# A change to a kernel

A Trainium2 kernel in raw Bass. Each change is traced through the code before it is run; then its result is given, and at the end why.

## The inputs

From the reference program:

~~~python
kernel_name = 'mk_adaln_ffn_d1_seqx_r4_f9f5dc'
~~~

The reference program's inputs, by name, type and shape:

~~~text
x: float32 [64, 64, 1024]
itok_B_8_3872: int32 [64]
L0_cond_log_dt: float32 [64]
L0_cond_C: float32 [64, 64, 2]
L0_cond_log_A_real: float32 [64, 64]
L0_cond_A_imag: float32 [64, 64]
L0_cond_D: float32 [64]
L0_ffn_gate_w: float32 [1024, 8]
L0_ffn_up_w: float32 [1024, 2048]
L0_ffn_down_w: float32 [2048, 1024]
L0_ffn_fc1_w: float32 [1024, 512]
L0_ffn_fc2_w: float32 [512, 1024]
L0_ffn_expert_w: float32 [512, 512]
L0_ffn_ln_gamma: float32 [1024]
L0_ffn_ln_beta: float32 [1024]
~~~

## The kernel

This version passes the check below. Parts that the changes do not touch are left out, as marked.

~~~python
import math
from contextlib import ExitStack
import concourse.bass as bass
from concourse import mybir
F32 = mybir.dt.float32
F16 = mybir.dt.float16
BF16 = mybir.dt.bfloat16
I32 = mybir.dt.int32
I16 = mybir.dt.int16
U8 = mybir.dt.uint8
ALU = mybir.AluOpType
ACT = mybir.ActivationFunctionType
AX = mybir.AxisListType
P = 128
B, H, L = 64, 64, 1024
N = 64
INT, LAT, NE = 2048, 512, 8
KT = L // P
CI = INT // P
CL = LAT // P
NC = CI + CL
PAIRS = H // 2
TILES = PAIRS // 2
LN_EPS = 1e-5
R = 32
KPAD = P + L
FC2_0, W1_0, UP_0, DN_0 = 0, CL, CL + 4, CL + 4 + 2 * KT
PIECES = DN_0 + CI
MAGIC = 1.5 * 2.0 ** 23
TWO_PI = 6.2831850
EXP_MASK = 0x7F800000
TINY = 2.0 ** -40
class Chain:
    def __init__(self, eng, sem):
        self.eng, self.sem, self.count, self.turn, self.per = eng, sem, 0, 0, 0
    def loop(self, turn, per):
        self.start, self.turn, self.per = self.count, turn, per
    def end_loop(self, turns):
        assert self.count - self.start == self.per
        self.count, self.turn = self.start + self.per * turns, 0
    def link(self, ins):
        ins.then_inc(self.sem, 1)
        self.count += 1
        self.eng.wait_ge(self.sem, self.count + self.turn * self.per)
def build(nc, x, itok, log_dt, C, log_A_real, A_imag, D, gate_w, up_w, down_w, fc1_w, fc2_w, expert_w,
          ln_gamma, ln_beta, out):
    k_dram = nc.dram_tensor("k_padded", (2, H, KPAD), F16)
    hid_dram = nc.dram_tensor("hidden_pairs", (PAIRS, P, 2, KT, P), F16)
    relu_dram = nc.dram_tensor("relu_scales", (PAIRS, P), BF16)
    with ExitStack() as top:
        def sb(name, shape, dt, stack=top):
            return stack.enter_context(nc.sbuf_tensor(name, shape, dt))
        W = sb("weights", [P, PIECES + 1, 2 * L], F16)
        gate = sb("gate", [P, KT, 2 * NE], F16)
# ... lines 55 to 59 left out
        scales = sb("scales", [P, 8], F32)
        s_up, s_w1, s_gate, s_down, s_fc2 = (scales[:, k:k + 1] for k in range(5))
# ... lines 62 to 64 left out
        with ExitStack() as both:
            x_mask = sb("x_mask", [P, L], BF16, both)
            mask = sb("mask", [P, KT, B], U8, both)
            prepare(nc, W, raw, gate, id16, ones16, x0, x_mask, mask, pair_scale, s_up, s_w1, s_gate, s_fc2, k_dram,
                    x, itok, log_dt, C, log_A_real, A_imag, D, gate_w, up_w, down_w, fc1_w, fc2_w, expert_w)
            conv(nc, W, raw, gate, id16, ones16, x0, x_mask, mask, pair_scale, rho, energy, scales, k_dram, hid_dram,
                 x, down_w)
        ffn(nc, W, raw, gate, id16, rho, energy, scales, hid_dram, relu_dram, x, ln_gamma, ln_beta, out)
def start_at_one(eng, *sems):
    for s in sems:
        eng.sem_inc(s, 1)
def first(t):
    return isinstance(t, int) and t == 0
def power_scale(dve, link, dst, src, target):
    link(dve.tensor_scalar(dst, src, TINY, None, ALU.max))
    link(dve.tensor_scalar(dst.bitcast(I32), dst.bitcast(I32), EXP_MASK, None, ALU.bitwise_and))
    link(dve.reciprocal(dst, dst))
    link(dve.tensor_scalar(dst, dst, target, None, ALU.mult))
def root_power(dve, link, dst, src, least):
    link(dve.tensor_scalar(dst, src, least, None, ALU.max))
    link(dve.tensor_scalar(dst.bitcast(I32), dst.bitcast(I32), EXP_MASK, None, ALU.bitwise_and))
    link(dve.tensor_scalar(dst.bitcast(I32), dst.bitcast(I32), 0.5, 127.0 * 2.0 ** 22, ALU.mult, ALU.add))
    link(dve.tensor_scalar(dst.bitcast(I32), dst.bitcast(I32), EXP_MASK, None, ALU.bitwise_and))
def norm_scale(dve, link, dst, src, target, least=TINY ** 2):
    root_power(dve, link, dst, src, least)
    link(dve.reciprocal(dst, dst))
# ... lines 91 to 94 left out
def prepare(nc, W, raw, gate, id16, ones16, x0, x_mask, mask, pair_scale, s_up, s_w1, s_gate, s_fc2, k_dram,
            x, itok, log_dt, C, log_A_real, A_imag, D, gate_w, up_w, down_w, fc1_w, fc2_w, expert_w):
    with ExitStack() as ctx:
        def sb(name, shape, dt):
            return ctx.enter_context(nc.sbuf_tensor(name, shape, dt))
        def psum(name, shape, dt=F32):
            return ctx.enter_context(nc.psum_tensor(name, shape, dt))
        def sem(name):
            return ctx.enter_context(nc.semaphore(name))
# ... lines 104 to 111 left out
        big = [sb(f"table{k}", [P, H, R], F32) for k in range(5)]
        id32, ones32 = (W[:, S0 + 14, 2 * LAT + P * k:2 * LAT + P * (k + 2)].bitcast(F32) for k in (1, 3))
        half = sb("half", [P, 1], F32)
        time_row = big[1][:, :, :].rearrange("p h r -> p (h r)")[:, 0:L // 2].bitcast(I16)
        position = big[2][:, 0:P * 4 // R, :].rearrange("p h r -> p (h r)").bitcast(I32).rearrange("p (k b) -> p k b", b=B)
        len_row = big[3][:, 0:B // R, :].rearrange("p h r -> p (h r)").bitcast(I32)
# ... lines 118 to 120 left out
        def cut(n):
            nxt[0] += n
            return small[0:H, nxt[0] - n:nxt[0]]
        logs, C_sb, aim = cut(N + 1), cut(2 * N), cut(N)
        t0, t1, t2, ex, q, p2 = (cut(N + 1) for _ in range(6))
        alpha, w_im, turns, fhalf, sin_w, sin_h = (cut(N) for _ in range(6))
        e_re, e_im, inv, f_re, f_im, s_re, s_im, u0, u1 = (cut(N) for _ in range(9))
        z_rows = cut(4 * P).rearrange("p (z s) -> p z s", z=4)
        kf = big[1][0:R, :, :]
        abs_sum = big[2][0:R, :, 0]
        k_sc = big[3][0:R, :, :]
        k_hi = big[4][0:R, :, :].bitcast(F16)[:, :, 0:R]
        k_lo = big[4][0:R, :, :].bitcast(F16)[:, :, R:2 * R]
# ... lines 134 to 139 left out
        sk = nxt_g[:, 192:256]
        bound = nxt_g[:, 256:260]
        d_row = nxt_g[0:1, 320:320 + H]
        count = nxt_g[:, 384:384 + R]
        z_cols = small[:, nxt[0] + 512:nxt[0] + 512 + 4 * H].rearrange("p (z h) -> p z h", z=4)
# ... lines 145 to 147 left out
        misc = psum("misc", [P, 512])
        z_ps, gate_ps = misc[:, 0:4 * H].rearrange("p (z h) -> p z h", z=4), misc[:, 256:320]
        fc2_ps, sk_ps = misc[:, 320:321], misc[:, 384:448]
        fc1_in, expert_in, cond_in, gate_in, fc2_in = map(sem, ("fc1_in", "expert_in", "cond_in", "gate_in", "fc2_in"))
        up_in = [sem(f"up_in{k}") for k in range(4)]
        consts, consts_a = sem("consts"), sem("consts_a")
        dve_c = sem("dve_chain")
        sines_asked, sines_done, z_ready, z_turned = map(sem, ("sines_asked", "sines_done", "z_ready", "z_turned"))
        ring_full, ring_free = sem("ring_full"), sem("ring_free")
        w1_sq_ready, w1_sq_used, w1_summed = map(sem, ("w1_sq_ready", "w1_sq_used", "w1_summed"))
        up_sq_ready, up_sq_used = sem("up_sq_ready"), sem("up_sq_used")
# ... lines 159 to 168 stand in the diff
            sp.dma_start(logs[:, 0:N], log_A_real).then_inc(cond_in, 16)
            sp.dma_start(logs[:, N:N + 1], log_dt.rearrange("(h o) -> h o", o=1)).then_inc(cond_in, 16)
            sp.dma_start(C_sb, C.rearrange("h n c -> h (n c)")).then_inc(cond_in, 16)
            sp.dma_start(aim, A_imag).then_inc(cond_in, 16)
            sp.dma_start(d_row, D.rearrange("(o h) -> o h", o=1)).then_inc(cond_in, 16)
            for j in range(2):
                sp.dma_start(len_i[j * B:j * B + B, :], itok.rearrange("(b o) -> b o", o=1)).then_inc(len_in, 16)
            sp.dma_start(len_row, itok.rearrange("(o b) -> o b", o=1).to_broadcast([P, B])).then_inc(len_in, 16)
            sp.dma_start(fc1_sb, fc1_w.rearrange("(c p) m -> p c m", p=P)).then_inc(fc1_in, 16)
            sp.dma_start(expert_sb, expert_w.rearrange("(c p) m -> p c m", p=P)).then_inc(expert_in, 16)
            sp.dma_start(raw(FC2_0 + 1, CL), fc2_w.rearrange("(c p) m -> p c m", p=P)).then_inc(fc2_in, 16)
# ... lines 180 to 187 left out
            for part in range(2):
                sp.dma_start(k_dram.ap()[part, :, 0:P], kpad0[0:H, :]).then_inc(k_out, 16)
            sp.wait_ge(k_split, 2)
            for part, k in enumerate((k_hi, k_lo)):
                sp.dma_start(bass.AP(k_dram, part * H * KPAD + P, [[R, R], [KPAD, H], [1, R]]), k).then_inc(k_out, 16)
# ... lines 193 to 195 left out
        def _(pool):
            pool.memset(id32, 0.0).then_inc(consts, 1)
            pool.wait_ge(consts, 1)
            pool.affine_select(out=id32, in_=id32, compare_op=ALU.not_equal, fill=1.0, base=0,
                               pattern=[[-1, P]], channel_multiplier=1).then_inc(consts, 1)
            pool.memset(ones32, 1.0).then_inc(consts, 1)
            pool.memset(ones16[:, :], 1.0).then_inc(consts, 1)
            pool.wait_ge(consts, 2)
            pool.tensor_copy(id16[:, :], id32).then_inc(consts, 1)
            pool.iota(count, pattern=[[1, R]], base=0, channel_multiplier=0,
                      allow_small_or_imprecise_dtypes=True).then_inc(consts_a, 1)
            pool.memset(kpad0, 0.0).then_inc(pad_ready, 1)
# ... lines 208 to 224 stand in the diff
            def up_square(j):
                if j % 4 == 0:
                    act.wait_ge(up_in[j // 4], 16)
                if j >= 2:
                    act.wait_ge(up_sq_used, j - 1)
                act.activation(up_sq[:, j % 2, :], raw(UP_0 + 1 + j)[:, 0, :], ACT.Square).then_inc(up_sq_ready, 1)
            def w1_chunk(k):
                u = 8 + k
                act.wait_ge(ring_full, u + 1)
                if k >= 2:
                    act.wait_ge(w1_sq_used, k - 1)
                act.activation(w1_sq[:, k % 2, :], ring[:, u % 2, :], ACT.Square).then_inc(w1_sq_ready, 1)
# ... lines 237 to 263 stand in the diff
        def _(pe):
            pe.wait_ge(consts, 5)
            pe.wait_ge(fc1_in, 16)
            for u in range(8):
                if u >= 2:
                    pe.wait_ge(ring_free, u - 1)
                for k in range(4):
                    c = u % 2 * 4 + k
                    ins = pe.transpose(ring[:, u % 2, k * P:k * P + P], fc1_sb[:, c, u // 2 * P:u // 2 * P + P], id32)
                ins.then_inc(ring_full, 1)
            pe.wait_ge(expert_in, 16)
            pe.wait_ge(ring_free, 8)
            def w1_colsum(k):
                pe.wait_ge(w1_sq_ready, k + 1)
                pe.matmul(w1_sum[:, :], ones16[:, :], w1_sq[:, k % 2, :], start=(k == 0),
                          stop=(k == KT - 1)).then_inc(w1_sq_used, 1)
            def up_colsum(j):
                pe.wait_ge(up_sq_ready, j + 1)
                for k in range(2):
                    ins = pe.matmul(up_sum[:, j % 2 * 2 + k, :], ones16[:, :], up_sq[:, j % 2, k * 512:k * 512 + 512],
                                    start=(j < 2), stop=(j >= 2 * KT - 2))
                ins.then_inc(up_sq_used, 1)
            def colsums(k):
                w1_colsum(k)
                up_colsum(k)
            for k in range(KT):
                u = 8 + k
                pe.wait_ge(ring_free, u - 1)
                for c in range(CL):
# ... lines 293 to 299 stand in the diff
                    ins.then_inc(z_turned, 1)
# ... lines 301 to 308 stand in the diff
                pe.wait_ge(ring_free, u - 1)
                for k in range(16):
                    h = 16 * g + k
# ... lines 312 to 323 stand in the diff
            chain = Chain(dve, dve_c)
            link = chain.link
            def expm1_parts(v, n):
                a, b, c, qq, pp = t0[:, 0:n], t1[:, 0:n], t2[:, 0:n], q[:, 0:n], p2[:, 0:n]
                link(dve.tensor_scalar(a, v, 1.0 / math.log(2.0), MAGIC, ALU.mult, ALU.add))
                link(dve.tensor_scalar(a, a, MAGIC, None, ALU.subtract))
                link(dve.scalar_tensor_tensor(out=b, in0=a, scalar=-0.693359375, in1=v, op0=ALU.mult, op1=ALU.add))
                link(dve.scalar_tensor_tensor(out=b, in0=a, scalar=2.12194440e-4, in1=b, op0=ALU.mult, op1=ALU.add))
                link(dve.tensor_scalar(qq, b, 1.0 / math.factorial(8), None, ALU.mult))
                for k in range(7, 0, -1):
                    link(dve.scalar_tensor_tensor(out=qq, in0=qq, scalar=1.0 / math.factorial(k), in1=b,
                                                  op0=ALU.add, op1=ALU.mult))
                link(dve.tensor_scalar(a, a, -126.0, 127.0, ALU.max, ALU.min))
                link(dve.tensor_scalar(pp.bitcast(I32), a, 127.0, 2.0 ** 23, ALU.add, ALU.mult))
                link(dve.tensor_tensor(c, pp, qq, ALU.mult))
                return c, pp
            def tt(o, a, b, op):
                link(dve.tensor_tensor(o, a, b, op))
            def to_fraction(o, a, k):
                link(dve.tensor_scalar(k, a, MAGIC, MAGIC, ALU.add, ALU.subtract))
                tt(o, a, k, ALU.subtract)
            dve.wait_ge(cond_in, 80)
            c, pp = expm1_parts(logs, N + 1)
            tt(ex, c, pp, ALU.add)
# ... lines 348 to 351 left out
            to_fraction(turns, u0, u1)
            link(dve.tensor_scalar(u0, w_im, 1.0 / (4.0 * math.pi), None, ALU.mult))
            link(dve.tensor_scalar(u1, u0, MAGIC, MAGIC, ALU.add, ALU.subtract))
            dve.tensor_tensor(fhalf, u0, u1, ALU.subtract).then_inc(sines_asked, 1)
            c, pp = expm1_parts(alpha, N)
            link(dve.scalar_tensor_tensor(out=s_re, in0=pp, scalar=-1.0, in1=c, op0=ALU.add, op1=ALU.add))
            tt(s_im, c, pp, ALU.add)
# ... lines 359 to 362 left out
            link(dve.tensor_tensor(mask[:, :, :], position, len_row.unsqueeze(1).to_broadcast([P, KT, B]),
                                   ALU.is_lt))
            dve.sem_inc(masks_ready, 1)
            dve.wait_ge(sines_done, 2)
            tt(e_im, s_im, sin_w, ALU.mult)
            tt(u0, s_im, sin_h, ALU.mult)
            tt(u0, u0, sin_h, ALU.mult)
            link(dve.scalar_tensor_tensor(out=e_re, in0=u0, scalar=-2.0, in1=s_re, op0=ALU.mult, op1=ALU.add))
            tt(u0, ea, ea, ALU.mult)
            tt(u1, aim, aim, ALU.mult)
            tt(u0, u0, u1, ALU.add)
            link(dve.reciprocal(inv, u0))
            tt(u0, e_im, aim, ALU.mult)
            tt(u1, e_re, ea, ALU.mult)
            tt(u0, u0, u1, ALU.subtract)
            tt(f_re, u0, inv, ALU.mult)
            tt(u0, e_re, aim, ALU.mult)
            tt(u1, e_im, ea, ALU.mult)
            tt(u0, u0, u1, ALU.add)
            link(dve.scalar_tensor_tensor(out=f_im, in0=u0, scalar=-1.0, in1=inv, op0=ALU.mult, op1=ALU.mult))
            cc = C_sb.rearrange("p (n c) -> p n c", c=2)
            tt(u0, f_re, cc[:, :, 0], ALU.mult)
            tt(u1, f_im, cc[:, :, 1], ALU.mult)
            tt(s_re, u0, u1, ALU.subtract)
            tt(u0, f_im, cc[:, :, 0], ALU.mult)
            tt(u1, f_re, cc[:, :, 1], ALU.mult)
            tt(s_im, u0, u1, ALU.add)
            for z, (a, fa, b, fb) in enumerate(((alpha, 1.0, alpha, 1.0), (turns, 1.0, turns, 1.0),
                                                (s_re, 2.0, s_im, -2.0), (s_im, -2.0, s_re, -2.0))):
                link(dve.tensor_scalar(z_rows[:, z, 0:N], a, fa, None, ALU.mult))
                link(dve.tensor_scalar(z_rows[:, z, N:2 * N], b, fb, None, ALU.mult))
            dve.memset(half[0:N, :], 0.25).then_inc(z_ready, 1)
# ... lines 395 to 432 stand in the diff
            gate_in_sb = gate_raw.rearrange("p k e -> p (k e)")
            dve.tensor_tensor(gate_sq, gate_in_sb, gate_in_sb, ALU.mult).then_inc(sums_in, 1)
            dve.wait_ge(fc2_in, 16)
            dve.tensor_reduce(fc2_max, raw(FC2_0 + 1, CL), AX.XY, ALU.max, apply_absolute_value=True).then_inc(sums_in, 1)
            dve.wait_ge(ring_free, 20)
            link(dve.tensor_tensor(kf[0:1, :, 0], kf[0:1, :, 0], d_row, ALU.add))
            dve.tensor_reduce(abs_sum, kf, AX.X, ALU.add, apply_absolute_value=True).then_inc(sums_in, 1)
            dve.wait_ge(sums_out, 2)
            power_scale(dve, link, sk, sk_ps, 2.0 ** 14)
            dve.tensor_tensor(k_sc, kf, sk[0:R, :].unsqueeze(2).to_broadcast([R, H, R]), ALU.mult).then_inc(k_scaled, 1)
            sk2 = sk.rearrange("p (t j) -> p t j", j=2)
# ... lines 444 to 446 left out
            power_scale(dve, link, s_fc2, fc2_ps, 2.0 ** 14)
            dve.wait_ge(w1_sq_used, KT)
# ... lines 449 to 451 left out
            dve.tensor_tensor(k_lo, k_sc, k_hi, ALU.subtract).then_inc(k_split, 1)
            norm_scale(dve, link, s_w1, bound[:, 1:2], 2.0 ** 14)
            link(dve.tensor_reduce(gate_sum, gate_ps.rearrange("p (k e) -> p e k", e=NE), AX.X, ALU.add))
            link(dve.tensor_reduce(gate_hl, gate_sum, AX.X, ALU.max))
            norm_scale(dve, link, s_gate, gate_hl, 2.0 ** 14)
            dve.sem_inc(gate_scaled, 1)
            dve.wait_ge(up_sq_used, 2 * KT)
            link(dve.tensor_reduce(bound[:, 2:3], up_sum[:, :, :], AX.XY, ALU.max))
            norm_scale(dve, link, s_up, bound[:, 2:3], 2.0 ** 14)
            dve.wait_ge(gate_hi, 1)
            link(dve.scalar_tensor_tensor(out=gate[:, :, NE:2 * NE], in0=gate_raw, scalar=s_gate, in1=gate[:, :, 0:NE],
                                          op0=ALU.mult, op1=ALU.subtract))
# ... lines 464 to 469 stand in the diff
    with ExitStack() as ctx:
        def sb(name, shape, dt):
            return ctx.enter_context(nc.sbuf_tensor(name, shape, dt))
        def psum(name, shape, dt=F32):
            return ctx.enter_context(nc.psum_tensor(name, shape, dt))
        def sem(name):
            return ctx.enter_context(nc.semaphore(name))
        xn = sb("xn", [P, 2, L], F32)
        x_hl = sb("x_hl", [P, 2, KT, P], F16)
        uT = sb("uT", [P, 2, 2, KT, P], F16)
        slab = sb("slab", [P, 2, 2, L], F16)
        hid32 = sb("hid32", [P, 2, KT, B], F32)
        hid = sb("hid", [P, 2, 2, KT, P], F16)
# ... lines 483 to 486 left out
        turned = [psum(f"turned{k}", [P, KT, P], F16) for k in range(2)]
        conv_ps = [psum(f"conv_ps{j}", [P, KT, B]) for j in range(2)]
        gram_diag = psum("gram_diag", [P, 512])[:, 0:P]
        squares = psum("squares", [P, L])
# ... lines 491 to 505 left out
        def backwards(part):
            return bass.AP(x_hl, part * L + P - 1, [[2 * L, P], [P, KT], [-1, P]])
        def chunks(rows):
            return rows.rearrange("p (k m) -> p k m", k=KT)
# ... lines 510 to 522 left out
        def _(sp):
            def load_x(t, b):
                load_x_pair(sp, x, xn[:, b, :], t, x_in[b])
            def load_slab(t, j):
                src = bass.AP(k_dram, (2 * t + j) * KPAD + 1, [[1, P], [H * KPAD, 2], [1, L]])
# ... lines 528 to 532 left out
            def step(t, b, more=True):
                if more:
                    sp.wait_ge(x_lo, t + 1)
                    load_x(t + 2, b)
# ... lines 537 to 541 left out
            for b in range(2):
                sp.sem_inc(stored[b], 16)
            load_slab(0, 0)
            load_slab(0, 1)
            load_x(1, 1)
            load_x(2, 0)
            sp.wait_ge(x_lo, 2)
            load_x(3, 1)
# ... lines 550 to 570 left out
        def _(pool):
# ... lines 572 to 575 left out
            def low_half(t, b, j):
                pool.wait_ge(hid_hi, 2 * t + j + 1)
                cols = hid[:, b, :, :, j * B:j * B + B]
                pool.tensor_tensor(cols[:, 1], hid32[:, j, :, :], cols[:, 0], ALU.subtract).then_inc(hid_lo, 1)
# ... lines 580 to 593 left out
        def _(act):
            def x_high(t, b):
# ... lines 596 to 598 left out
                act.activation(backwards(0), chunks(rows(t, b)), ACT.Copy, scale=tau[:, b:b + 1]).then_inc(x_hi, 1)
            def piece_high(p, scale):
                act.wait_ge(piece_lo, 1 + p)
                act.activation(W[:, bass.ds(p, 1), 0:L], W[:, bass.ds(p + 1, 1), :].bitcast(F32), ACT.Copy,
                               scale=scale).then_inc(piece_hi, 1)
# ... lines 604 to 614 left out
            for lo, hi, scale, n in PHASES:
                if lo == 5:
                    act.wait_ge(down_in, 16 * (CI - EARLY))
                for i in loop(act, lo, hi):
                    for b in range(2):
# ... lines 620 to 626 left out
                        piece_high(pieces(t, n)[0], scale)
# ... lines 628 to 633 left out
                        if n == 2:
                            piece_high(pieces(t, n)[1], scale)
            for b in range(2):
                t = PAIRS + b
                piece_high(UP_0 + t - 2, s_down)
# ... lines 639 to 643 left out
        def _(pe):
            def turn(t):
# ... lines 646 to 648 left out
                for k in range(2):
                    for c in range(KT):
                        ins = pe.transpose(turned[k][:, c, :], x_hl[:, k, c, :], id16[:, :])
                ins.then_inc(x_turned, 1)
            def gram(t, b):
                pe.wait_ge(hid_hi, 2 * t + 2)
                pe.wait_ge(gram_used, 1 + t)
                for c in range(KT):
                    ins = pe.matmul(gram_ps, hid[:, b, 0, c, :], hid[:, b, 0, c, :], start=(c == 0), stop=(c == KT - 1))
                ins.then_inc(gram_done, 1)
            def convolve(t, b, before=True):
                pe.wait_ge(u_ready, 2 * t + 2)
                for j in range(2):
# ... lines 662 to 664 left out
                    for d in range(KT):
                        for ks, ku in ((0, 0), (0, 1), (1, 0)):
                            c0 = d * P
                            ins = pe.matmul(conv_ps[j][:, d:KT, :], slab[:, j, ks, c0:c0 + P],
                                            uT[:, b, ku, 0:KT - d, j * B:j * B + B],
                                            start=(d == ks == ku == 0), stop=(d == KT - 1 and ks == 1))
# ... lines 671 to 689 left out
        def _(dve):
# ... lines 691 to 699 left out
            def x_low(t, b):
                dve.wait_ge(x_hi, t + 1)
                dve.scalar_tensor_tensor(out=backwards(1), in0=chunks(rows(t, b)), scalar=tau[:, b:b + 1],
                                         in1=backwards(0), op0=ALU.mult, op1=ALU.subtract).then_inc(x_lo, 1)
# ... lines 704 to 709 left out
            def token_energy(t):
                dve.wait_ge(gram_done, 1 + t + 1)
                link(dve.tensor_tensor(gram_diag, gram_ps, id16[:, :], ALU.mult))
                dve.tensor_reduce(energy[:, bass.ds(t, 1)], gram_diag, AX.X, ALU.add).then_inc(gram_used, 1)
            def piece_low(p, scale):
                dve.wait_ge(piece_hi, p + 1)
                dve.scalar_tensor_tensor(out=W[:, bass.ds(p, 1), L:2 * L], in0=W[:, bass.ds(p + 1, 1), :].bitcast(F32),
                                         scalar=scale, in1=W[:, bass.ds(p, 1), 0:L], op0=ALU.mult,
                                         op1=ALU.subtract).then_inc(piece_lo, 1)
            def step(t, b, scale, n, last=False, scale_down=False):
# ... lines 720 to 722 left out
                if scale_down:
                    dve.wait_ge(down_summed, 1)
                    norm_scale(dve, link, s_down, sum_ps, 2.0 ** 14)
                    dve.sem_inc(down_scaled, 1)
                piece_low(pieces(t, n)[0], scale)
# ... lines 728 to 730 left out
                if n == 2:
                    piece_low(pieces(t, n)[1], scale)
# ... lines 733 to 737 left out
            for lo, hi, scale, n in PHASES:
                if lo == SQUARED:
                    dve.wait_ge(piece_squared, CI)
                    dve.tensor_reduce(down_row[:, :], down_sq[:, :], AX.X, ALU.max).then_inc(rows_squared, 1)
                if hi == PAIRS // 2:
                    hi -= 1
                for i in loop(dve, lo, hi):
                    if hi - lo > 1:
                        chain.loop(i - lo, 2 * 6)
                    for b in range(2):
                        step(2 * i + b, b, scale, n, scale_down=first_down(lo, b))
                if hi - lo > 1:
# ... lines 750 to 762 stand in the diff
    with ExitStack() as ctx:
        def sb(name, shape, dt):
            return ctx.enter_context(nc.sbuf_tensor(name, shape, dt))
        def psum(name, shape, dt=F32):
            return ctx.enter_context(nc.psum_tensor(name, shape, dt))
        def sem(name):
            return ctx.enter_context(nc.semaphore(name))
        hid = sb("hid_tile", [P, 2, 2, 2, KT, P], F16)
        h_hl = sb("h_hl", [P, HR, 2, TT], F16)
        r_buf = sb("r_buf", [P, 2, TT], F32)
        h32 = sb("h32", [P, 2, TT], F32)
        route = sb("route", [P, TT], F32)
        gamma = sb("gamma", [P, L], F32)
        beta = sb("beta", [P, L], F32)
        z = raw(PIECES)[:, 0, :].rearrange("p (b m) -> p b m", b=2)
        ones32 = sb("ones_f", [P, P], F32)
        xr = sb("xr", [P, 2, L], F32)
        theta = rho[:, :]
        k_route = energy[:, :]
        relu_scale = sb("relu_scale", [P, TT], BF16)
        tmp = sb("tmp", [P, 4], F32)
        g_lo, logits, top = (sb(name, [P, 2, NE], F32)[:, :, :] for name in ("g_lo", "logits", "top"))
        s_tok = sb("s_tok", [P, 2], F32)
        diag = route[:, :].rearrange("p (s m) -> p s m", s=2)
        stats = sb("stats", [P, 2, 6], F32)
        mv = sb("mv", [P, 2], F32)
        ln = sb("ln", [P, 6], F32)
        acc = psum("acc", [P, 2, 2, 512])
        up_ps = psum("up_ps", [P, 3, 512])
        route_bank = psum("route_bank", [P, 512])
        gate_ps = route_bank[:, 0:4 * NE].rearrange("p (s e) -> p s e", s=2)
        route_ps = route_bank[:, TT:2 * TT].rearrange("p (s m) -> p s m", s=2)
        nu_ps = up_ps[0:PAIRS, 2, TT:TT + P]
        nu, nu_rows = z[:, 0, 0:PAIRS], z[0:PAIRS, 0, 64:128].bitcast(BF16)
        nu16, id_bf = z[:, 0, 128:144].bitcast(BF16), z[:, 0, 192:256].bitcast(BF16)
# ... lines 798 to 800 left out
        ln_in, dve_c, consts = sem("ln_in"), sem("dve_chain3"), sem("consts3")
# ... lines 802 to 818 left out
        def _(sp):
            def load_hid(T, b):
                for s in range(2):
                    sp.dma_start(hid[:, b, s, :, :, :].rearrange("p a k m -> p (a k m)"),
                                 hid_dram.ap()[bass.ds(2 * T + s, 1), :, :, :, :].rearrange("o p a k m -> p (o a k m)")
                                 ).then_inc(hid_in[b], 16)
            def load_x(T):
                for s in range(2):
                    if not first(T):
                        sp.wait_ge(out_stored[s], 32 * T)
                    for j in range(2):
                        sp.dma_start(xr[j * B:j * B + B, s, :],
                                     x[:, bass.ds(4 * T + 2 * s + j, 1), :].rearrange("b o l -> (b o) l")
                                     ).then_inc(xr_in[s], 16)
            def load_relu_scale(T):
                sp.wait_ge(up_free, 1 + T * NC - CL)
                sp.dma_start(relu_scale[:, :], bass.AP(relu_dram, T * TT, [[0, P], [1, TT]])).then_inc(relu_scale_in, 16)
            def store_out(T):
                for s in range(2):
                    sp.wait_ge(z_added, 1 + 4 * T + 2 * s + 2)
                    for j in range(2):
# ... lines 840 to 851 stand in the diff
                    T = 2 * i + b
                    sp.wait_ge(up_done, (T - 1) * NC)
                    load_hid(T, b)
                    store_out(T - 2)
                    load_x(T - 1)
                    load_relu_scale(T)
            store_out(TILES - 2)
            load_x(TILES - 1)
            store_out(TILES - 1)
            for s in range(2):
                sp.wait_ge(out_stored[s], 32 * TILES)
        @block.gpsimd
        def _(pool):
            def low_half(T, c):
# ... lines 866 to 868 left out
                pool.tensor_tensor(h_hl[:, c % HR, 1, :], h32[:, c % 2, :], h_hl[:, c % HR, 0, :],
                                   ALU.subtract).then_inc(h_lo, 1)
            pool.memset(ones32[:, :], 1.0).then_inc(consts, 1)
            pool.wait_ge(ln_in, 32)
            def gamma_half(T, s):
                for k in range(2):
                    pool.wait_ge(z_done, 1 + 4 * T + 2 * s + k + 1)
                    pool.tensor_tensor(z[:, k, :], z[:, k, :], gamma[:, k * 512:k * 512 + 512],
                                       ALU.mult).then_inc(z_scaled, 1)
            def tile(T, more):
                for c in range(2, NC):
                    low_half(T, c)
                    if c in (9, 11):
                        s = (c - 9) // 2
                        pool.wait_ge(xr_in[s], 32 * T + 32)
                        pool.tensor_tensor(xr[:, s, :], xr[:, s, :], beta[:, :], ALU.add).then_inc(xb_done, 1)
                for s in range(2):
                    gamma_half(T, s)
                    if more:
                        low_half(T + 1, s)
            low_half(0, 0)
            low_half(0, 1)
# ... lines 891 to 898 stand in the diff
                act.wait_ge(up_free, 1 + n + 1)
                if c < CI:
                    if c >= 2:
                        act.wait_ge(h_lo, n - 1)
                    act.activation(h32[:, c % 2, :], r_buf[:, c % 2, :], ACT.Square).then_inc(squared, 1)
                act.wait_ge(down_done, 1 + T * NC + max(c + 1 - HR, 0))
                if c < CI:
                    act.activation(h_hl[:, c % HR, 0, :], r_buf[:, c % 2, :], ACT.Square).then_inc(h_hi, 1)
                else:
                    act.activation(h_hl[:, c % HR, 0, :], h32[:, c % 2, :], ACT.Copy).then_inc(h_hi, 1)
            def root(T, s):
                act.wait_ge(root_asked, 2 * T + s + 1)
                act.activation(ln[:, 1:2], ln[:, 0:1], ACT.Sqrt).then_inc(root_done, 1)
            def norm(T, s):
                act.wait_ge(norm_ready, 2 * T + s + 1)
                for k in range(2):
                    act.wait_ge(z_added, 1 + 4 * T + (k + 1) * s)
                    act.activation(z[:, k, :], acc[:, s, k, :], ACT.Identity, bias=ln[:, 5:6],
                                   scale=ln[:, 4:5]).then_inc(z_done, 1)
            def tile(T, more):
                for c in range(1, NC):
                    split(T, c)
                root(T, 0)
                norm(T, 0)
                root(T, 1)
# ... lines 924 to 929 left out
        def _(pe):
# ... lines 931 to 934 left out
            def up(T, c, b):
                pe.wait_ge(up_free, 1 + T * NC + max(c - 2, 0))
                for k in range(KT):
                    if c < CI:
                        piece, col = UP_0 + 2 * k + c // 8, c % 8 * P
                    else:
                        piece, col = W1_0 + k // 2, k % 2 * LAT + (c - CI) * P
                    stat = [W[:, piece, a * L + col:a * L + col + P] for a in range(2)]
                    mov = [hid[:, b, :, a, k, :] for a in range(2)]
                    ins = three(slot_of(c), stat, mov, k == 0, k == KT - 1)
                ins.then_inc(up_done, 1)
            def down(T, c):
                pe.wait_ge(h_lo, T * NC + c + 1)
                piece = DN_0 + c if c < CI else FC2_0 + c - CI
                for s in range(2):
                    for k in range(2):
                        stat = [h_hl[:, c % HR, a, s * P:s * P + P] for a in range(2)]
                        mov = [W[:, piece, a * L + k * 512:a * L + k * 512 + 512] for a in range(2)]
# ... lines 953 to 956 left out
            def gate_logits(T, b):
                pe.wait_ge(diag_ready, 1 + T)
                for s in range(2):
                    for k in range(KT):
                        for a in ((0, 1) if k == 0 else (1, 0)):
                            w = NE if a else 2 * NE
                            ins = pe.matmul(gate_ps[:, s, 0:w], hid[:, b, s, a, k, :], gate[:, k, 0:w],
                                            start=(k == a == 0), stop=(k == KT - 1 and a == 0), skip_group_check=bool(a))
# ... lines 965 to 981 left out
                            ins.then_inc(route_done, 1)
                        if c == LAG:
                            pe.wait_ge(z_done, 1 + 4 * T)
                        if c >= LAG:
                            down(T, c - LAG)
                    for c in range(NC - LAG, NC):
                        down(T, c)
        @block.vector
        def _(dve):
            chain = Chain(dve, dve_c)
            link = chain.link
# ... lines 993 to 1009 stand in the diff
            dve.tensor_copy(nu16, nu).then_inc(nu_ready, 1)
            dve.wait_ge(nu_turned, 1)
            dve.tensor_copy(nu_rows, nu_ps).then_inc(nu_copied, 1)
            tt(theta, theta, nu, ALU.mult)
            tt(theta, theta, theta, ALU.mult)
            for factor in (s_up, s_down, s_up):
                link(dve.tensor_scalar(theta, theta, factor, 2.0 ** 62, ALU.mult, ALU.min))
            link(dve.scalar_tensor_tensor(out=theta, in0=theta, scalar=LN_EPS, in1=theta,
                                          op0=ALU.mult, op1=ALU.mult))
            tt(k_route, nu, nu, ALU.mult)
            link(dve.tensor_scalar(k_route, k_route, q, None, ALU.mult))
            def carry_wait():
                dve.tensor_copy(tmp[0:1, 3:4], tmp[0:1, 2:3])
            def route_weights(T):
                dve.wait_ge(gate_done, T + 1)
                link(dve.tensor_copy(g_lo, gate_ps[:, :, NE:2 * NE]))
                tt(logits, gate_ps[:, :, 0:NE], g_lo, ALU.add)
                carry_wait()
                dve.max(top[:, 0, :], logits[:, 0, :])
                link(dve.max(top[:, 1, :], logits[:, 1, :]))
                tt(s_tok[:, :], top[:, :, 0], top[:, :, 1], ALU.add)
                for s in range(2):
                    link(dve.tensor_scalar(diag[:, s, :], id16[:, :], s_tok[:, s:s + 1], k_route[:, bass.ds(2 * T + s, 1)],
                                           ALU.mult, ALU.mult))
                dve.sem_inc(diag_ready, 1)
            def evacuate(T, c):
                n = T * NC + c
# ... lines 1037 to 1042 left out
            def layernorm(T, s):
# ... lines 1044 to 1051 left out
                dve.tensor_tensor(ln[:, 0:1], mv[:, 1:2], theta[:, bass.ds(2 * T + s, 1)], ALU.add).then_inc(root_asked, 1)
                dve.wait_ge(root_done, 2 * T + s + 1)
                link(dve.reciprocal(ln[:, 2:3], ln[:, 1:2]))
                link(dve.scalar_tensor_tensor(out=ln[:, 3:4], in0=ln[:, 0:1], scalar=ln[:, 2:3], in1=ln[:, 2:3],
                                              op0=ALU.mult, op1=ALU.mult))
                link(dve.tensor_scalar(ln[:, 3:4], ln[:, 3:4], -0.5, 1.5, ALU.mult, ALU.add))
                dve.wait_ge(z_done, 1 + 4 * T + 2 * s)
                tt(ln[:, 4:5], ln[:, 2:3], ln[:, 3:4], ALU.mult)
                dve.scalar_tensor_tensor(out=ln[:, 5:6], in0=mv[:, 0:1], scalar=-1.0, in1=ln[:, 4:5],
                                         op0=ALU.mult, op1=ALU.mult).then_inc(norm_ready, 1)
            def add_z(T, s):
                for k in range(2):
# ... lines 1064 to 1068 left out
                    dve.tensor_tensor(cols, cols, z[:, k, :], ALU.add).then_inc(z_added, 1)
# ... lines 1070 to 1100 left out
def kernel(**inputs):
# ... lines 1102 to 1110 left out
    args.append(nc.dram_tensor("out_0", (B, H, L), F32, kind="ExternalOutput").ap())
# ... lines 1112 to 1114 left out
~~~

## The check

Each version is built for the chip and then run in the instruction-level simulator with its race detector on. The run must end, and the outputs must be finite and agree with the reference within bounds. A version can fail by a data race, a semaphore race, a deadlock, NaN or inf, wrong values, a read of memory that it has not written, or a refusal by the build. The simulator fills memory that was never written with NaN and refuses most reads of bytes that still belong to an earlier tile.

## Change 1, to the kernel above

~~~diff
--- before.py
+++ after.py
@@ -159,10 +159,15 @@
         table_asked, table_done, tables = map(sem, ("table_asked", "table_done", "tables"))
         sums_in, sums_out, k_ready, k_scaled, k_split, k_out = map(
             sem, ("sums_in", "sums_out", "k_ready", "k_scaled", "k_split", "k_out"))
+        decay_ready, decay_asked = sem("decay_ready"), sem("decay_asked")
         gate_scaled, gate_hi = sem("gate_scaled"), sem("gate_hi")
         pad_ready, down_in = sem("pad_ready"), sem("down_early")
         len_in, iotas, masks_ready, x_masked = map(sem, ("len_in", "iotas", "masks_ready", "x_masked0"))
         x_in = sem("x_in")
+        def wide(col):
+            return col.unsqueeze(2).to_broadcast([P, H, R])
+        def steps(row):
+            return row.unsqueeze(1).to_broadcast([P, H, R])
         block = ctx.enter_context(nc.Block())
         @block.sync
         def _(sp):
@@ -208,17 +213,21 @@
             pool.iota(time_row, pattern=[[1, L]], base=0, channel_multiplier=0).then_inc(iotas, 1)
             pool.iota(position, pattern=[[P, KT], [0, B]], base=0, channel_multiplier=1).then_inc(iotas, 1)
             pool.wait_ge(masks_ready, 1)
+            pool.wait_ge(decay_ready, 1)
+            pool.tensor_tensor(big[1][:, :, :], wide(z_cols[:, 0, :]), steps(count), ALU.mult).then_inc(decay_asked, 1)
             pool.wait_ge(x_in, 32)
             pool.tensor_tensor(x0, x0, x_mask[:, :], ALU.mult).then_inc(x_masked, 1)
+            pool.wait_ge(table_done, 4)
+            pool.tensor_tensor(big[0][:, :, :], big[0][:, :, :], big[1][:, :, :], ALU.mult).then_inc(tables, 1)
         @block.scalar
         def _(act):
+            act.wait_ge(sines_asked, 1)
+            act.activation(sin_w, turns, ACT.Sin, scale=TWO_PI).then_inc(sines_done, 1)
+            act.activation(sin_h, fhalf, ACT.Sin, scale=TWO_PI).then_inc(sines_done, 1)
             for u in range(8):
                 act.wait_ge(ring_full, u + 1)
                 act.activation(fc1T[:, u // 2, u % 2 * 512:u % 2 * 512 + 512], ring[:, u % 2, :],
                                ACT.Copy).then_inc(ring_free, 1)
-            act.wait_ge(sines_asked, 1)
-            act.activation(sin_w, turns, ACT.Sin, scale=TWO_PI).then_inc(sines_done, 1)
-            act.activation(sin_h, fhalf, ACT.Sin, scale=TWO_PI).then_inc(sines_done, 1)
             def table(n, func, t, scale=1.0):
                 act.wait_ge(table_asked, n)
                 act.activation(t[:, :, :], t[:, :, :], func, scale=scale).then_inc(table_done, 1)
@@ -237,27 +246,29 @@
                 act.activation(raw(W1_0 + 1 + k // 2)[:, 0, k % 2 * 512:k % 2 * 512 + 512], ring[:, u % 2, :],
                                ACT.Copy).then_inc(ring_free, 1)
                 up_square(k)
-            for k in range(5):
+            for k in range(4):
                 w1_chunk(k)
             table(1, ACT.Sin, big[0], TWO_PI)
+            w1_chunk(4)
+            table(2, ACT.Sin, big[3], TWO_PI)
             w1_chunk(5)
+            table(3, ACT.Sin, big[4], TWO_PI)
+            act.wait_ge(decay_asked, 1)
+            act.activation(big[1][:, :, :], big[1][:, :, :], ACT.Exp).then_inc(table_done, 1)
+            table(4, ACT.Exp, big[2])
             w1_chunk(6)
-            table(3, ACT.Sin, big[3], TWO_PI)
             w1_chunk(7)
-            table(4, ACT.Sin, big[4], TWO_PI)
-            table(2, ACT.Exp, big[1])
-            table(5, ACT.Exp, big[2])
-            for j in range(KT, KT + 4):
-                up_square(j)
             for g in range(4):
                 u = 16 + g
                 act.wait_ge(ring_full, u + 1)
                 act.activation(kf[:, 16 * g:16 * g + 16, :], ring[0:R, u % 2, :].rearrange("p (h r) -> p h r", r=R),
                                ACT.Copy).then_inc(ring_free, 1)
-            for j in range(KT + 4, 2 * KT):
+            for j in range(KT, 2 * KT - 2):
                 up_square(j)
             act.wait_ge(k_scaled, 1)
             act.activation(k_hi, k_sc, ACT.Copy).then_inc(k_split, 1)
+            for j in range(2 * KT - 2, 2 * KT):
+                up_square(j)
             act.wait_ge(gate_scaled, 1)
             act.activation(gate[:, :, 0:NE], gate_raw, ACT.Copy, scale=s_gate).then_inc(gate_hi, 1)
         @block.tensor
@@ -293,7 +304,7 @@
                     ins = pe.matmul(ring[:, u % 2, :], fc1T[:, c, k * P:k * P + P], expert_sb[:, c, :],
                                     start=(c == 0), stop=(c == CL - 1))
                 ins.then_inc(ring_full, 1)
-                if k == 1:
+                if k == 0:
                     pe.wait_ge(z_ready, 1)
                     for z in range(4):
                         ins = pe.transpose(z_ps[:, z, :], z_rows[:, z, :], id32[0:H, 0:H])
@@ -301,8 +312,6 @@
                 if k:
                     colsums(k - 1)
             colsums(KT - 1)
-            for j in range(KT, KT + 4):
-                up_colsum(j)
             pe.wait_ge(tables, 2)
             for g in range(4):
                 u = 16 + g
@@ -312,12 +321,14 @@
                     ins = pe.matmul(ring[0:R, u % 2, k * R:k * R + R], big[3][:, h, :], big[0][:, h, :],
                                     start=True, stop=True)
                 ins.then_inc(ring_full, 1)
+            for j in range(KT, KT + 2):
+                up_colsum(j)
             pe.wait_ge(sums_in, 2)
             pe.matmul(fc2_ps, ones32, fc2_max, start=True, stop=True)
             pe.matmul(gate_ps, ones32, gate_sq, start=True, stop=True).then_inc(sums_out, 1)
             pe.wait_ge(sums_in, 3)
             pe.matmul(sk_ps, ones32[0:R, :], abs_sum, start=True, stop=True).then_inc(sums_out, 1)
-            for j in range(KT + 4, 2 * KT):
+            for j in range(KT + 2, 2 * KT):
                 up_colsum(j)
         @block.vector
         def _(dve):
@@ -395,38 +406,31 @@
             link(dve.memset(half[N:P, :], 0.0))
             dve.wait_ge(z_turned, 1)
             link(dve.tensor_copy(z_cols, z_ps))
+            dve.sem_inc(decay_ready, 1)
             dve.wait_ge(consts_a, 1)
-            def wide(col):
-                return col.unsqueeze(2).to_broadcast([P, H, R])
-            def steps(row):
-                return row.unsqueeze(1).to_broadcast([P, H, R])
             t_alpha, t_turns, p1, pq = (z_cols[:, z, :] for z in range(4))
             b0, b1, b2, b3, b4 = (b_[:, :, :] for b_ in big)
             tt(b0, wide(t_turns), steps(count), ALU.mult)
             link(dve.tensor_scalar(b0, b0, half[:, 0:1], None, ALU.add))
-            link(dve.tensor_scalar(b1, b0, MAGIC, MAGIC, ALU.add, ALU.subtract))
-            dve.tensor_tensor(b0, b0, b1, ALU.subtract).then_inc(table_asked, 1)
-            dve.wait_ge(table_asked, 1)
-            dve.tensor_tensor(b1, wide(t_alpha), steps(count), ALU.mult).then_inc(table_asked, 1)
+            link(dve.tensor_scalar(b3, b0, MAGIC, MAGIC, ALU.add, ALU.subtract))
+            dve.tensor_tensor(b0, b0, b3, ALU.subtract).then_inc(table_asked, 1)
             link(dve.tensor_scalar(t_turns, t_turns, float(R), None, ALU.mult))
             link(dve.tensor_scalar(b2[:, :, 0], t_turns, MAGIC, MAGIC, ALU.add, ALU.subtract))
             tt(t_turns, t_turns, b2[:, :, 0], ALU.subtract)
-            link(dve.tensor_scalar(t_alpha, t_alpha, float(R), None, ALU.mult))
+            link(dve.tensor_scalar(sk, t_alpha, float(R), None, ALU.mult))
             tt(b2, wide(t_turns), steps(count), ALU.mult)
             link(dve.tensor_scalar(b3, b2, MAGIC, MAGIC, ALU.add, ALU.subtract))
             dve.tensor_tensor(b3, b2, b3, ALU.subtract).then_inc(table_asked, 1)
-            dve.wait_ge(table_asked, 3)
+            dve.wait_ge(table_asked, 2)
             link(dve.tensor_scalar(b2, b2, 0.25, None, ALU.add))
             link(dve.tensor_scalar(b4, b2, MAGIC, MAGIC, ALU.add, ALU.subtract))
             dve.tensor_tensor(b4, b2, b4, ALU.subtract).then_inc(table_asked, 1)
-            dve.wait_ge(table_asked, 4)
-            dve.tensor_tensor(b2, wide(t_alpha), steps(count), ALU.mult).then_inc(table_asked, 1)
+            dve.wait_ge(table_asked, 3)
+            dve.tensor_tensor(b2, wide(sk), steps(count), ALU.mult).then_inc(table_asked, 1)
             dve.wait_ge(table_done, 3)
             tt(b3, b3, wide(pq), ALU.mult)
             tt(b4, b4, wide(p1), ALU.mult)
             tt(b3, b3, b4, ALU.add)
-            dve.wait_ge(table_done, 4)
-            dve.tensor_tensor(b0, b0, b1, ALU.mult).then_inc(tables, 1)
             dve.wait_ge(table_done, 5)
             dve.tensor_tensor(b3, b3, b2, ALU.mult).then_inc(tables, 1)
             dve.wait_ge(gate_in, 16)
@@ -464,6 +468,7 @@
 def conv(nc, W, raw, gate, id16, ones16, x0, x_mask, mask, pair_scale, rho, energy, scales, k_dram, hid_dram, x, down_w):
     EARLY = 10
     s_up, s_w1, s_gate, s_down, s_fc2 = (scales[:, k:k + 1] for k in range(5))
+    root, q, aux = (scales[:, k:k + 1] for k in range(5, 8))
     PHASES = ((1, 2, s_fc2, 2), (2, 3, s_w1, 2), (3, 5, s_up, 2), (5, 9, s_up, 1), (9, 10, s_down, 1),
               (10, PAIRS // 2, s_down, 1))
     SQUARED = 9
@@ -750,13 +755,23 @@
                     chain.end_loop(hi - lo)
             step(PAIRS - 2, 0, s_down, 1)
             step(PAIRS - 1, 1, s_down, 1, last=True)
+            link(dve.tensor_tensor(aux, s_w1, s_gate, ALU.mult))
+            link(dve.tensor_tensor(aux, aux, s_fc2, ALU.mult))
+            link(dve.reciprocal(q, aux))
+            for factor in (s_up, s_down, s_up):
+                link(dve.tensor_tensor(q, q, factor, ALU.mult))
+            link(dve.tensor_scalar(q, q, 2.0 ** -60, 2.0 ** 60, ALU.max, ALU.min))
+            link(dve.reciprocal(aux, q))
+            link(dve.tensor_scalar(aux, aux, 1.0, None, ALU.min))
+            root_power(dve, link, root, aux, 2.0 ** -100)
+            link(dve.tensor_scalar(root, root, 2.0 ** -8, None, ALU.mult))
             for b in range(2):
                 for j in range(2):
                     mask_hid(PAIRS - 2 + b, j)
                 piece_low(UP_0 + PAIRS - 2 + b, s_down)
                 token_energy(PAIRS - 2 + b)
 def ffn(nc, W, raw, gate, id16, rho, energy, scales, hid_dram, relu_dram, x, ln_gamma, ln_beta, out):
-    s_up, s_w1, s_gate, s_down, s_fc2 = (scales[:, k:k + 1] for k in range(5))
+    s_up, s_down, root, q = (scales[:, k:k + 1] for k in (0, 3, 5, 6))
     TT = 2 * P
     HR = 4
     LAG = 3
@@ -840,12 +855,14 @@
                         sp.dma_start(out[:, bass.ds(4 * T + 2 * s + j, 1), :].rearrange("b o l -> (b o) l"),
                                      xr[j * B:j * B + B, s, :]).then_inc(out_stored[s], 16)
             load_hid(0, 0)
-            load_hid(1, 1)
-            load_x(0)
             sp.wait_ge(nu_copied, 1)
             sp.dma_start(relu_dram.ap(), nu_rows).then_inc(nu_stored, 16)
             sp.wait_ge(nu_stored, 16)
             sp.dma_start(relu_scale[:, :], bass.AP(relu_dram, 0, [[0, P], [1, TT]])).then_inc(relu_scale_in, 16)
+            load_hid(1, 1)
+            load_x(0)
+            sp.dma_start(gamma[:, :], ln_gamma.rearrange("(o l) -> o l", o=1).to_broadcast([P, L])).then_inc(ln_in, 16)
+            sp.dma_start(beta[:, :], ln_beta.rearrange("(o l) -> o l", o=1).to_broadcast([P, L])).then_inc(ln_in, 16)
             load_relu_scale(1)
             with sp.Fori(1, TILES // 2) as i:
                 for b in range(2):
@@ -891,8 +908,6 @@
             tiles(pool, tile)
         @block.scalar
         def _(act):
-            act.dma_start(gamma[:, :], ln_gamma.rearrange("(o l) -> o l", o=1).to_broadcast([P, L])).then_inc(ln_in, 16)
-            act.dma_start(beta[:, :], ln_beta.rearrange("(o l) -> o l", o=1).to_broadcast([P, L])).then_inc(ln_in, 16)
             start_at_one(act, z_done)
             def split(T, c):
                 n = T * NC + c
@@ -993,17 +1008,6 @@
             def tt(o, a, b_, op):
                 link(dve.tensor_tensor(o, a, b_, op))
             start_at_one(dve, up_free, diag_ready, z_added)
-            root, q = tmp[:, 0:1], tmp[:, 1:2]
-            tt(tmp[:, 2:3], s_w1, s_gate, ALU.mult)
-            tt(tmp[:, 2:3], tmp[:, 2:3], s_fc2, ALU.mult)
-            link(dve.reciprocal(q, tmp[:, 2:3]))
-            for factor in (s_up, s_down, s_up):
-                tt(q, q, factor, ALU.mult)
-            link(dve.tensor_scalar(q, q, 2.0 ** -60, 2.0 ** 60, ALU.max, ALU.min))
-            link(dve.reciprocal(tmp[:, 2:3], q))
-            link(dve.tensor_scalar(tmp[:, 2:3], tmp[:, 2:3], 1.0, None, ALU.min))
-            root_power(dve, link, root, tmp[:, 2:3], 2.0 ** -100)
-            link(dve.tensor_scalar(root, root, 2.0 ** -8, None, ALU.mult))
             norm_scale(dve, link, k_route, energy[:, :], 0.5, TINY)
             link(dve.tensor_scalar(nu, k_route, root, None, ALU.mult))
             link(dve.tensor_copy(id_bf, id16[:, :]))
~~~

### Trace

1. Diff in order.
- Prepare declarations: semaphores `decay_ready`, `decay_asked`; helpers `wide`, `steps` move ahead of the block.
- Pool: alpha times count into `big[1]`, later `big[0] *= big[1]` with `tables`.
- Scalar: sines ahead of the fc1T copies; tables re-ordered; `up_square` groups re-split.
- PE: z transposes at k == 0; up column sums re-split.
- Vector: `decay_ready`, b3 as temporary, `sk` holds R*alpha, `table_asked` renumbered.
- Conv: `root`, `q`, `aux` in `scales` columns 5 to 7, computed after the last step.
- Ffn: names taken from `scales`; SP loads re-ordered, gamma and beta moved from scalar to SP; scalar-constant code removed, with its writes of `tmp`.

2. Can the Pool product read unready data? It reads `z_cols[:, 0, :]` and `count`. Vector does `link(dve.tensor_copy(z_cols, z_ps))`, whose link waits for completion, then `dve.sem_inc(decay_ready, 1)`. `count` is Pool's own iota, issued before the time_row and position iotas. Vector's mask op reads `position`, and Pool waits `masks_ready` after it. Each Q7 core works its own 16 partitions in order, so the later iota's completion covers `count`. The Vector wait on `iotas` is presumably in the omitted lines 359-362.

3. Can Pool's write of `big[1]` hit a live reader? `time_row` lives there and feeds `x_mask`; its reader is in omitted lines, but `decay_ready` comes much later in the linked Vector chain. Vector's former temporary b1 is now b3, so Vector no longer writes `big[1]` through b1. `z_cols[:, 0]` is not altered either: `link(dve.tensor_scalar(sk, t_alpha, float(R), ...))` writes `sk`, while `t_turns` is other columns. `sk` is [P, 64], the width `wide` needs. Its later write by `power_scale` comes long after `wide(sk)` is consumed. Its aliases in omitted lines cannot be checked.

4. Is b3 overwritten while `b0 = b0 - b3` reads it? The wait on `table_asked` 1 is gone. Four linked Vector ops follow before b3 or the `sk`-dependent b2 matters: t_turns scale, b2 column, t_turns subtract, sk. Vector is strict FIFO, and each link waits for a later instruction's completion. The same reliance appears at `dve.max(top[:, 0, :], ...)` followed by one linked max. The subtract is therefore finished before b3 is written.

5. Counts of `table_asked`: b0 gives 1, b3 gives 2, b4 gives 3, b2 gives 4. Vector waits 2 before the in-place b2 add, since the b3 subtract read b2. It waits 3 before rewriting b2. Scalar: `table(1, big[0])`, `table(2, big[3])`, `table(3, big[4])`, then big[1] after `decay_asked`, then `table(4, big[2])`. So `table_done` 3 means b0, b3, b4; 4 adds big[1]; 5 adds b2. Vector's waits 3 and 5 and Pool's wait 4 match their operands.

6. `tables` now has one increment from Pool and one from Vector. PE waits for 2, the total, so neither can stand in for the other. `kf` overwrites `big[1]` only after `ring_full` 17, after `tables` 2, so Pool's read is over. Pool's operands are all SBUF fp32: legal.

7. Deadlock around the sines? Scalar first waits `sines_asked`; Vector reaches it from `cond_in` without needing the ring. PE stalls at u = 2 on `ring_free` 1 until scalar proceeds. At k = 0 PE waits `z_ready`, which needs `sines_done` 2, already issued by scalar. Scalar chunk k needs `ring_full` 9 + k: chunk 0 is produced before that wait, and chunk 1 after. Chunk 3 needs `w1_sq_used` 2, from `colsums(1)` after PE chunk 2. Table 1 comes after chunk 3, and by then z_turned has happened. No cycle.

8. Middle and end of prepare. Chunks 6 and 7 follow the tables; PE blocked at chunk 6 and beyond holds nothing the tables need. PE then waits `tables` 2. Pool waits `x_in` 32 before its product; if that load came after SP's `k_split` wait it would be a cycle. The x load is in omitted lines; eight lines precede the pad stores and are a natural place, but that cannot be confirmed.

9. Up squares: scalar runs 8..13 after the four kf copies. Square 10 waits `up_sq_used` 9, from colsum 8, after PE's ring groups. Square 12 waits 11, from colsum 10, which follows `sums_in` 3. Vector gives that after `ring_free` 20, which scalar has given. Square 13 waits 12. Then `k_scaled` needs `sums_out` 2, already behind PE. Squares 14 and 15 wait 13 and 14. `gate_scaled` needs k_split and w1 sums, no up sum. Vector's `up_sq_used` 16 is met. All finish; start flags still fall at j < 2 and stop at j >= 14.

10. Misc bank: z transposes at k == 0 precede Vector's `z_ps` read through `z_turned`; the next PE writes to that bank wait `sums_in` 2, later on Vector. No bank overlap.

11. Conv scalars: `scales` has 8 columns, so 5..7 exist. `aux` is written before it is read, every op linked, outside the counted loop, after `chain.end_loop`. `s_down` was set at phase 9. The arithmetic equals the removed lines. `scales` is passed on to ffn. Any omitted use of the names or of columns 5..7 is unseen.

12. Ffn `tmp`: removed lines wrote `tmp[:, 2:3]`. But `carry_wait` still has `dve.tensor_copy(tmp[0:1, 3:4], tmp[0:1, 2:3])`. No printed line now writes column 2. Is this a NaN read? Before `tmp`, ffn allocates 16384 + 4096 + 2048 + 2048 + 1024 + 4096 + 4096 + 512 + 8192 + 512 = 43008 bytes. Conv starts 2560 bytes up (x_mask 2048, mask 512), and its first six buffers end at 43520, with `hid` spanning 35328 to 43520. If addresses are stacked in that order, `tmp` lands on bytes conv wrote: finite fp16 values. Nothing printed consumes column 3, so values stay right. In raw allocation the simulator's NaN fill applies only to never-written bytes. A residual risk stays if reuse is tracked or the addresses differ.

13. Ffn SP: `nu_copied` needs Vector and PE, with Pool's ones32 memset before `ln_in`. None needs `load_hid(1, 1)` or gamma. Gamma and beta are issued before `load_relu_scale(1)`, whose wait needs Pool's low halves, which need `ln_in` 32. The order is right, and both DMAs together are the full 32.

14. Weighing: semaphores and buffers close. The riskiest new access is the stale read of `tmp` column 2, closed only by unused output and previously written bytes; next the Pool `big[1]` write, closed by `pool.wait_ge(decay_ready, 1)`. The forecast is a pass, with G as the main alternative.

Verdict before the run: it passes the check (chance of passing: 68 in 100).

### Result

The version read memory that it had not written, or went out of bounds.

~~~text
RuntimeError: Attempt to read data for sbuf tensor tmp (id: 44) accessed memory that's potentially conflicting with
  - hid (line 477, 
~~~

## Trying a fix

Step 12: `carry_wait` still reads `tmp[0:1, 2:3]` after its writers went. `tmp` (id 44) is the reading tensor; `hid`, line 477, is conv's, whose leftovers do not license the read. The message is cut there. One linked memset of `tmp` supplies the write.

~~~diff
--- before.py
+++ after.py
@@ -1009,4 +1009,5 @@
                 link(dve.tensor_tensor(o, a, b_, op))
             start_at_one(dve, up_free, diag_ready, z_added)
+            link(dve.memset(tmp[:, :], 0.0))
             norm_scale(dve, link, k_route, energy[:, :], 0.5, TINY)
             link(dve.tensor_scalar(nu, k_route, root, None, ALU.mult))
~~~

The memset makes all four columns of `tmp` belong to it before `route_weights` first calls `carry_wait`, and the link orders it ahead of that copy. It adds one chain count where the removed code added many, before the printed later uses, and no space. The removed writes went to the same tensor after conv, so the new write adds no overlap. A second fault behind this one, in a left-out use or the moved loads, remains the main risk. Chance of passing: 88 in 100.

The patched version passed the check.

The run confirms that an owned write before `carry_wait` cures the refused read; the patched version was not run on a chip. The patch adds one linked memset and gives up no printed overlap or part of the change. No printed line uses what `carry_wait` copies, so by the printed code the memset changes no output and only quiets the check. "The removed writes went to the same tensor" holds, but they covered columns 0 to 2, while `tmp[:, :]` also covers column 3. Reading `root` in `carry_wait` would be another place to mend.

## Why change 1 failed

The rule that decides is in the stated check: most reads of bytes that still belong to an earlier tile are refused, whatever value they hold and whether or not the result is used. Before the change, `tt(tmp[:, 2:3], s_w1, s_gate, ALU.mult)` and the later writes made the column `tmp`'s own.

On a chip (not run) the copy would move stale bytes into column 3, which no printed line reads, so by the code only the checker objects.

The trace in hindsight. Step 12 went wrong, and step 14 repeated it. Step 12 quoted the right line and placed `tmp` inside conv's `hid` with the correct sums, then closed the suspicion because `hid` had been written and nothing printed consumes column 3.

That rested on only never-written bytes being refused, with reuse tracking left as a residual risk. The stated check also refuses most reads of bytes that still belong to an earlier tile, so landing inside `hid` was the failure itself, not the excuse. The patched version keeps the same copy and passes once `tmp` has its own write.

Step 4 also miscounts: five linked Vector operations, not four, stand between the subtract that reads b3 and the next write of b3. The extra one is `tt(b2, wide(t_turns), steps(count), ALU.mult)`. Its conclusion is unaffected.

To carry over. When a change moves computed values out of a scratch buffer, find every remaining read of that buffer, dummy copies included, and see that each either follows a write of the bytes it reads under the buffer's own name, or is removed or pointed at a live buffer. Most reads of bytes left by an earlier buffer fail this check even when the bytes are finite and the result is unused.
